# A change to a kernel

A Trainium2 kernel in raw Bass. Each change is traced through the code before it is run; then its result is given, and at the end why.

## The inputs

From the reference program:

~~~python
kernel_name = 'mk_xattn_ffn_d2_seqx_r4_5add20'
~~~

The reference program's inputs, by name, type and shape:

~~~text
x: float32 [4, 512, 256]
ctx_1024: float32 [4, 512, 256]
L0_xattn_W_diff: float32 [256, 256]
L0_xattn_b_diff: float32 [256]
L0_xattn_ln_g: float32 [256]
L0_xattn_ln_b: float32 [256]
L0_xattn_W1: float32 [1024, 256]
L0_xattn_b1: float32 [1024]
L0_xattn_W2: float32 [256, 1024]
L0_xattn_b2: float32 [256]
L0_ffn_W_in: float32 [256, 256]
L0_ffn_b_in: float32 [256]
L0_ffn_W_gate: float32 [256, 8]
L0_ffn_b_gate: float32 [8]
L0_ffn_W1: float32 [8, 256, 1024]
L0_ffn_b1: float32 [8, 1024]
L0_ffn_W2: float32 [8, 1024, 256]
L0_ffn_b2: float32 [8, 256]
L0_ffn_W_out: float32 [256, 256]
L0_ffn_b_out: float32 [256]
L1_xattn_Wq: float32 [256, 256]
L1_xattn_bq: float32 [256]
L1_xattn_Wk: float32 [256, 256]
L1_xattn_bk: float32 [256]
L1_xattn_Wv: float32 [256, 256]
L1_xattn_bv: float32 [256]
L1_xattn_Wo: float32 [256, 256]
L1_xattn_bo: float32 [256]
L1_ffn_w_red: float32 [256, 16]
L1_ffn_wg: float32 [8, 16]
L1_ffn_W1: float32 [8, 256, 512]
L1_ffn_b1: float32 [8, 512]
L1_ffn_W2: float32 [8, 512, 256]
L1_ffn_b2: float32 [8, 256]
~~~

## The kernel

This version passes the check below. Parts that the changes do not touch are left out, as marked.

~~~python
import numpy as np
import concourse.bass as bass
from concourse import mybir
from contextlib import ExitStack
from itertools import islice
F32 = mybir.dt.float32
F32R = mybir.dt.float32r
F16 = mybir.dt.float16
I32 = mybir.dt.int32
U32 = mybir.dt.uint32
ALU = mybir.AluOpType
ACT = mybir.ActivationFunctionType
# ... lines 13 to 36 left out
P_AT = {i: k for k, i in enumerate(P_ORDER)}
# ... lines 38 to 41 left out
    def wait_ge(self, sem, value):
        if value > self.seen.get(sem.name, 0):
            self.eng.wait_ge(sem, value)
            self.seen[sem.name] = value
class Steps:
    def __init__(self, sem):
        self.sem, self.n, self.last = sem, {}, None
# ... lines 49 to 55 left out
        self.mm, self.ev, self.before = (full, use), (out, use), (out, use - 1)
class Ring:
# ... lines 58 to 69 left out
    def rest(self, w):
        assert self.at == self.total, (self.at, self.total)
        for i, (_, _, out) in enumerate(self.banks):
            w.wait_ge(out, self.base[i] + (self.at + len(self.banks) - 1 - i) // len(self.banks))
def weave(*gens):
    gens = [g for g in gens if g is not None]
    while gens:
        for g in list(gens):
            if next(g, gens) is gens:
                gens.remove(g)
def beside(main, *sides, drain=True):
    due = [0.0] * len(sides)
    for _ in main:
        for i, (side, rate) in enumerate(sides):
            due[i] += rate
            while due[i] >= 1:
                due[i] -= 1
                next(side, None)
    for side, _ in sides:
        weave(side if drain else None)
def pause(n):
    for _ in range(n):
        yield
def chain(*gens):
    for g in gens:
        yield from g
def nothing():
    return iter(())
class Zone:
    def __init__(self, nc, start, length):
        self.nc, self.start, self.end, self.at = nc, start, start + length, start
    def __call__(self, name, *shape, dt=F32):
        t = self.nc.alloc_sbuf_tensor_at(name, list(shape), dt, offset=self.at)
        n = 2 if dt == F16 else 4
        for s in shape[1:]:
            n *= s
        self.at += n + (-n) % 32
        assert self.at <= self.end, (name, shape, self.at - self.end)
        return t
def build(nc, a, out):
    ctx = ExitStack()
    with ctx:
        sems = {}
        def sem(name):
            if name not in sems:
                sems[name] = ctx.enter_context(nc.semaphore("s_" + name))
            return sems[name]
        b0 = nc.sbuf_base + (-nc.sbuf_base) % 64
        PZ = Zone(nc, b0, 40 * K)
        WA = Zone(nc, PZ.end, 20 * K)
        SZ = Zone(nc, WA.end, 19 * K)
        MZ = Zone(nc, SZ.end, 128 * K)
        assert MZ.end <= nc.sbuf_usable_end
        X = PZ("X", 128, NT, D)
        ident, identh = PZ("ident", 128, 128), PZ("identh", 128, 128, dt=F16)
        bc_off = PZ.at
        bc = PZ("bc", 128, 7, D)
        bgate = PZ("bgate", 128, E)
        Win_off = PZ.at
        Win = PZ("Win", 128, 2, D)
        bin_off = PZ.at
        bin_ = PZ("bin_", 128, D)
        Wg = PZ("Wg", 128, 2, E)
        Wout_off = PZ.at
        Wout = PZ("Wout", 128, 2, D)
        Wqkv = PZ("Wqkv", 128, 4, 2, D)
        wred, wg8 = PZ("wred", 128, 2, 16), PZ("wg8", 8, 16)
        pp, b1m = PZ("pp", 128, 16), PZ("b1m", 128, 64)
        U, ones = PZ("U", 128, 128), PZ("ones", 128, 128)
        io8, ioj = PZ("io8", 128, E), PZ("ioj", 128, 32)
# ... lines 140 to 146 stand in the diff
        def stats(zone, name, n):
            return zone("st" + name, 128, n, 6), zone("mv" + name, 128, n, 2), zone("ve" + name, 128, n), zone("nt" + name, 128, 4 * n)
        LNZ = Zone(nc, SZ.start + 16 * K, 3 * K)
        lnq, lno = ([stats(LNZ, f"{k}{i}", 4) for i in range(2)] for k in "qo")
        lnx = [stats(LNZ, "x0", 4), stats(LNZ, "x1", 4 * (NB - 1))]
        shx = [of[2] for of in lnx]
        sums = [LNZ(f"sums{i}", 128, 8) for i in range(2)]
        rr8 = [LNZ(f"r{i}", 128, 24) for i in range(2)]
        rinv = [LNZ(f"rinv{i}", 128, 4) for i in range(2)]
        TZ = Zone(nc, LNZ.at, LNZ.end - LNZ.at)
        tv, trash = TZ("tv", 128, 2, NT), TZ("trash", 128, N0)
        WG = TZ("WG", 128, 2, E)
        prow, qrow, qmask = TZ("prow", 128, 8), TZ("qrow", 128, 4), TZ("qmask", 128, 2, E)
        gi0, di0, gi1, di1 = (TZ(n, 128, k) for n, k in (("gi0", N0), ("di0", N0), ("gi1", N1), ("di1", N1)))
        TQ, TC, LQ, LC = (MZ(n, 128, 4, D) for n in ("TQ", "TC", "LQ", "LC"))
        DT = [MZ(f"DT{i}", 128, 2, S) for i in range(2)]
        LT = [MZ(f"LT{i}", 128, 2, S) for i in range(2)]
        ET = [MZ(f"ET{i}", 128, 4, S) for i in range(2)]
        CT = MZ("CT", 128, 4, D)
        vz = Zone(nc, SZ.start, 16 * K)
        VW = [z(f"VW{i}", 128, 4, D + 1) for i, z in enumerate((vz, vz, MZ, MZ))]
        UZ = MZ("UZ", 128, 4, D)
        stage = [MZ.at, MZ.at + 4 * K, MZ.at + 8 * K]
        Q = [MZ(f"Q{i}", 128, 4, D) for i in (1, 2)]
        HT = [MZ("HT0", 128, 2, 2, S, dt=F16)]
        XB = MZ("XB", 128, 4, D)
        Q.insert(0, MZ("Q0", 128, 4, D))
        HT.append(MZ("HT1", 128, 2, 2, S, dt=F16))
        gt_at = MZ.at
        G32 = [MZ(f"G32_{i}", 128, S) for i in range(4)]
        GT = [MZ(f"GT{i}", 128, 2, S, dt=F16) for i in range(8)]
        FZ = Zone(nc, MZ.at, MZ.end - MZ.at)
        gz = Zone(nc, gt_at, 40 * K)
        KVC = [gz(f"KVC{i}", 128, 2, S) for i in range(2)]
        KHL = [gz(f"KHL{i}", 128, 2, S, dt=F32R) for i in range(2)]
        VAB = gz("VAB", 128, 4, NH, 32)
        SR0 = [gz(f"SR0_{i}", 128, CH) for i in range(3)]
        SR = [FZ(f"SR{i}", 128, CH) for i in range(3)]
        SRS = [nc.alloc_sbuf_tensor_at(f"SRs{i}", [128, CH], F32, offset=o) for i, o in enumerate(stage)]
        lgz, top, idxu = FZ("lgz", 128, NT, E), FZ("top", 128, NT, 8), FZ("idxu", 128, NT, 8)
        lnm = [stats(FZ, f"m{i}", 4) for i in range(2)]
        XZ = Zone(nc, SZ.start, 16 * K)
        XN = XZ("XN", 128, 4, D)
        XTH = XZ("XTH", 128, 4, D)
        HL = XZ("HL", 128, 4, 2 * D, dt=F16)
        gt = Zone(nc, SZ.start + 9 * K, 3 * K)
        WT, BT = gt("WT", 128, 4, 128), gt("BT", 128, 2, 128)
        b2m0 = nc.alloc_sbuf_tensor_at("b2m0", [128, E * D], F32, offset=WA.start)
        SRW = [nc.alloc_sbuf_tensor_at(f"SRW{i}", [128, CH], F32, offset=WA.start + 4 * i * K) for i in range(3)]
        SRD = [nc.alloc_sbuf_tensor_at(f"SRD{i}", [128, CH], F32, offset=MZ.start + (64 + 4 * i) * K) for i in range(6, 12)]
        SRD.append(nc.alloc_sbuf_tensor_at("SRD12", [128, CH], F32, offset=FZ.start + 12 * K))
        assert FZ.start + 16 * K <= nc.sbuf_usable_end
        class Experts:
            def __init__(self, L, starts, hc, n, func, b1, b2, te, rings, rows=None):
                self.L, self.hc, self.n, self.func, self.b1, self.b2, self.te = L, hc, n, func, b1, b2, te
                n1, n2 = E * 128, E * D
                def blocks(name, n, os):
                    return [nc.alloc_sbuf_tensor_at(f"{name}{L}_{i}", [128, n], F16, offset=o) for i, o in enumerate(os)]
                self.w1h, self.w1l, self.w2 = (
                    blocks(name, n, [o + 2 * n * i for o in os for i in range(k)])
                    for name, n, os, k in zip(("w1h", "w1l", "w2_"), (n1, n1, 2 * n2), starts, (hc, hc, hc // 2)))
                w2 = [t[:, :].rearrange("p (e x n) -> p e x n", x=2, n=D) for t in self.w2]
                self.w2h, self.w2l = ([t[:, :, i, :] for t in w2] for i in range(2))
                k = hc // 4 * 2 + 1
                width, dt = ((2 * D, F16), (2 * D + 2, F32))[L]
                self.xr = [(rows or rings)(f"xr{L}_{i}", 128, width, dt=dt) for i in range(XR[L])]
                self.xt = [rings(f"xt{L}_{i}", 128, 4, TOK, dt=F16) for i in range(2)]
                self.ob = [rings(f"ob{L}_{i}", 128, D) for i in range(3)]
# ... lines 215 to 231 left out
        class Routing:
            def __init__(self, L, ns, n, small, big, te, gi, di):
# ... lines 234 to 243 left out
                self.Q, self.R = big(f"Qh{L}", 128, ns * 4, 128, dt=F16), big(f"Rh{L}", 128, ns * 4, 128, dt=F16)
# ... lines 245 to 269 left out
        OS = [nc.alloc_sbuf_tensor_at(f"OS{i}", [128, S], F32, offset=o) for i, o in enumerate((Win_off, Wout_off))]
# ... lines 271 to 300 left out
        for name, ids, total in (
# ... lines 302 to 306 left out
            for k, i in enumerate(ids):
# ... lines 308 to 390 left out
                if b == 1:
                    p["gate_weights"]()
            sp1 = chain(sp1, p["split"]("p"))
            m3 = p["mlp"](NB - 1)
            beside(islice(m3, 8), (pres, 1.0), drain=False)
            beside(m3, (pres, 2.0), (sp1, 2.0), drain=False)
            beside(last, (pres, 1.0), (islice(sp1, 21), 1.14), drain=False)
            p["route"](R0)
            weave(islice(sp1, 6))
            ex = p["experts"](E0)
            next(ex)
            weave(islice(sp1, 6))
            weave(islice(ex, 1))
            weave(sp1)
            weave(ex)
            p["combine_begin"]()
            mix = [p["combine"](b) for b in range(NB)]
            for g in mix:
                next(g)
            p["clear"](0)
            weave(mix[0])
            p["norms"]([0])
            beside(chain(*mix[1:]), (p["qprep"](0), QR))
            p["first_loaded"]()
            weave(p["load_v"](0))
            p["clear"](1)
            weave(p["load_v"](1))
            p["norms"]([1, 2, 3])
            m0 = p["maxima"](0)
            beside(islice(m0, 40), (p["qprep"](1), 1.0))
            p["attend_loads"]()
            def gates(bs):
                for b in bs:
                    yield from p["gate"](b)
            tails, down = {}, p["split"]("o")
            for b in range(NB):
                if 1 <= b < NB - 1:
                    p["load_half"](b + 1, 1)
                last = b + 1 == NB
                if last:
                    p["wg_norm"]()
                beside(p["attend"](b, tails),
                       (chain(tails[b - 1] if b else nothing(), p["load_v"](b + 1) if 1 <= b < NB - 1 else nothing(),
                              p["qprep"](b + 2) if b + 2 < NB else nothing(),
                              chain(p["split"]("n"), islice(down, 1), pause(6), islice(down, 4), pause(4), islice(down, 4)) if last else nothing()), 1.0 if b else 1.3),
                       (gates(range(NB - 1)) if last else chain(nothing() if b else m0, p["maxima"](b + 1, b + 2 if b + 2 < NB else None)),
                        1.1 if b else 1.6))
            p["attend_done"]()
            weave(islice(tails[NB - 1], 8))
            beside(chain(tails[NB - 1], gates([NB - 1])), (down, 0.3), drain=False)
            p["route"](R1)
            ex = p["experts"](E1)
            next(ex)
            weave(down)
            weave(ex)
            p["finish"]()
        def sync_program(sync):
            w = Waits(sync)
            n = {}
            bO, M, S2, s2 = ring("o"), ring("M"), ring("S2"), []
            def load(name, o, i):
                n[name] = n.get(name, 0) + 16
                return sync.dma_start(o, i).then_inc(sem("d_" + name), 16)
            def start():
                load("x0", X[:, 0:4, :], xv[0])
                load("c", CT[:, :, :], cv[0])
                load("ident", ident[:, :], a["ident"])
                load("pp", pp[:, :], a["pp"])
# ... lines 459 to 466 stand in the diff
                    w.wait_ge(sem("d_vw"), 16 * (b - 1))
                load(f"ctt{b % 2}", KVC[b % 2][:, :, :], a["ctxT"][b])
            def loads1():
                load("x1", X[:, 4:8, :], xv[1])
                load("x2", X[:, 8:12, :], xv[2])
                load("x3", X[:, 12:16, :], xv[3])
                load("wd", Wqkv[:, ::3, :, :], a["Wqkv"][:, ::3])
            def loads2():
                load("wb", Win[:, :, :], a["Win"])
                load("wb", bin_[:, :], a["L0_ffn_b_in"].partition_broadcast(128))
                load("wb", Wg[:, :, :], a["Wg"])
                load("wb", bgate[:, :], a["L0_ffn_b_gate"].partition_broadcast(128))
                load("wb", U[:, :], a["U"])
                load("wb", io8[:, :], a["io8"])
                load("wb", ioj[:, :], a["ioj"])
                load("wb", Wout[:, :, :], a["Wout"])
                load("wb", b1m[:, :], a["b1m0"])
            def pre(b):
                if b:
                    w.wait_ge(sem("tanh"), b)
                    load("c", CT[:, :, :], cv[b])
                else:
                    start_biases()
                yield from pause(16)
            def kv(b):
                yield from pause(10)
                if b + 2 < NB:
                    kv_load(b + 2)
            def split(tag):
                chunks, ring, turns = splits[tag]
                def fetch(i):
                    if tag == "m" and i == 8:
                        w.wait_ge(sem("h_lo"), NB)
                        w.wait_ge(sem("x1"), NB - 1)
                    if tag == "p" and i == 0:
                        w.wait_ge(*lo_token("m", 12))
                    if tag == "p" and i == 1:
                        w.wait_ge(sem("x1"), NB)
                    if tag == "p" and i == 9:
                        w.wait_ge(*lo_token("m", 13))
                    if tag == "p" and i == 10:
                        w.wait_ge(*lo_token("m", 15))
                    if tag == "p" and i == 14:
                        w.wait_ge(sem("d01"), 1)
                    if tag == "n" and i == 4:
                        w.wait_ge(bO.banks[0][2], bO.base[0] + 4 * (NB - 1))
                    if tag == "o" and i == 4:
                        w.wait_ge(bO.banks[0][2], bO.base[0] + 4 * NB)
                    if turns[i] in turns[:i]:
                        w.wait_ge(*lo_token(tag, i - 1 - turns[i - 1::-1].index(turns[i])))
                    src = chunks[i][0]
                    buf = ring[turns[i]][:, :]
                    load(slot_of[tag, i], shaped(buf, src), src)
                ahead = 10 if tag == "p" else 3 if tag == "m" else 2 if tag == "o" else len(ring)
                if tag == "m":
                    w.wait_ge(sem("x1"), 1)
                if tag == "o":
                    w.wait_ge(*lo_token("n"))
                for i in range(ahead):
                    fetch(i)
                yield
                for i in range(len(chunks)):
                    yield
                    if i + ahead < len(chunks):
                        fetch(i + ahead)
                    yield
            def experts(M):
                yield
# ... lines 535 to 547 left out
            def qprep(b):
# ... lines 549 to 552 left out
                for c in range(2):
                    w.wait_ge(*M.take().ev)
                    load(f"qw{c}", qd[b].rearrange("q p c n -> p q c n")[:, :, c, :], QHL[c][:, :, :].bitcast(F32))
                    if b == 0 and c == 1:
# ... lines 557 to 559 left out
                        for j in range(2):
                            for g, x in enumerate((0, 0, 1)):
# ... lines 562 to 564 left out
            def load_half(b, half):
# ... lines 566 to 572 left out
                for j in range(2):
                    for g, x in enumerate((0, 1, 0)):
# ... lines 575 to 656 left out
        def tensor_program(pe):
# ... lines 658 to 667 left out
            def transpose4(r, tiles):
                k = r.take()
                w.wait_ge(*k.before)
                for i, t in enumerate(tiles):
# ... lines 672 to 714 left out
            def mlp(b):
# ... lines 716 to 718 left out
                for hc in range(8):
# ... lines 720 to 722 left out
                    for n, (wt, i, c) in enumerate(seq):
# ... lines 724 to 728 left out
                for t in range(4):
                    k = Y.take()
                    w.wait_ge(*k.before)
                    for hc in range(8):
# ... lines 733 to 735 left out
                        for n, (i, x) in enumerate(((0, 0), (0, 1), (1, 0))):
# ... lines 737 to 837 left out
            def place(r, b, y):
# ... lines 839 to 843 left out
                for m in range(n):
                    ins = pe.matmul(k.ap[:, 0:128], r.Q[:, m, :], r.R[:, m, :], start=m == 0, stop=m == n - 1)
# ... lines 846 to 862 left out
            def experts(M):
# ... lines 864 to 880 left out
                def up(j):
# ... lines 882 to 885 left out
                    for hc in range(hc_n):
# ... lines 887 to 892 left out
                        for i, (wt, xc) in enumerate(seq):
# ... lines 894 to 965 left out
            def maxima(b, ahead=None):
                for half in range(2):
                    w.wait_ge(*q_loaded(b))
                    w.wait_ge(sem(f"d_ks{b % 2}{half}"), 96 * (b // 2 + 1))
                    for t in range(4):
                        for s in range(4 * half, 4 * half + 4):
# ... lines 972 to 976 left out
                            for j, k in enumerate(ks):
# ... lines 978 to 1090 left out
        def scalar_program(act):
# ... lines 1092 to 1168 left out
            def split(tag):
# ... lines 1170 to 1173 left out
                for i, (_, hi, _) in enumerate(chunks):
# ... lines 1175 to 1341 left out
        def vector_program(v):
# ... lines 1343 to 1359 left out
            def ln_sums(tiles, of, at=0, ready=None):
                for i, t in enumerate(tiles):
# ... lines 1362 to 1401 left out
            def pre(b):
                i, q, r, kp = b % 2, Q[b % 3], rr8[b % 2], XB
# ... lines 1404 to 1422 left out
                    ins = v.tensor_scalar(kp[:, t, :], TC[:, t, :], r[:, 12 + t:13 + t], r[:, t:t + 1], ALU.mult, ALU.add)
                ins.then_inc(*c.up("v"))
                kp_done = c.last
                yield from pause(2 + LL[b] // 2)
                w.wait_ge(*kp_done)
                w.wait_ge(sem("lnq"), b + 1)
                for t in range(4):
                    ins = v.scalar_tensor_tensor(out=TQ[:, t, :], in0=TQ[:, t, :], scalar=r[:, 8 + t:9 + t], in1=kp[:, t, :], op0=ALU.mult, op1=ALU.subtract)
                ins.then_inc(*c.up("dif"))
                yield
                for b2 in range(1, NB):
                    if b2 == 2 and LL[b] == 0:
                        log_difference(b)
                    if b == 0:
                        w.wait_ge(sem(f"d_x{b2}"), 16)
                        ln_sums([X[:, 4 * b2 + t, :] for t in range(4)], lnx[1], 4 * (b2 - 1))
                    if b2 > LL[b]:
                        yield
                if LL[b]:
                    log_difference(b)
                if b == 0:
                    sc = x_scalars(4 * (NB - 1), lnx[1], shx[1])
                    xs.update({b2: sc[4 * (b2 - 1):4 * b2] for b2 in range(1, NB)})
                yield
                for _ in range(4):
                    T.take()
                    yield
            def s_exp(b):
                for mc in range(4):
                    Sx.take()
                    yield
            def rest(b):
                i, q, z = b % 2, Q[b % 3], UZ
                w.wait_ge(sem("d_qb"), 16 * (b + 1))
                for t in range(4):
                    k = Y.take()
                    w.wait_ge(*k.mm)
                    v.reciprocal(rinv[i][:, t:t + 1], k.ap[:, D:D + 1]).then_inc(*c.up("v"))
                    w.wait_ge(*c.last)
                    v.scalar_tensor_tensor(out=q[:, t, :], in0=k.ap[:, 0:D], scalar=rinv[i][:, t:t + 1], in1=q[:, t, :],
                                           op0=ALU.mult, op1=ALU.add).then_inc(k.out, 1)
                    f_done[t] = k.ev
                    if t == 1:
                        yield
                sc = ln_stats([q[:, t, :] for t in range(4)], lnq[i], [f_done[t] for t in range(4)])
                w.wait_ge(sem("h_lo"), b)
                for t in range(4):
                    ins = v.tensor_scalar(z[:, t, :], q[:, t, :], *sc[t], ALU.subtract, ALU.mult)
                ins.then_inc(*c.up("z"))
                yield from pause(1 + RP)
                for cc in range(2):
                    k = T.take()
                    w.wait_ge(*k.mm)
                    v.tensor_scalar(z[:, :, cc * 128:(cc + 1) * 128], k.ap.rearrange("p (t n) -> p t n", t=4), pp[:, cc:cc + 1], pp[:, 2 + cc:3 + cc],
                                    ALU.mult, ALU.add).then_inc(k.out, 1)
                w.wait_ge(*k.ev)
                zc = z[:, :, :].rearrange("p t (c n) -> p c t n", c=2)
                hi, lo = (HT[b % 2][:, i, :, :].rearrange("p c (t n) -> p c t n", t=4) for i in range(2))
                for cc in range(2):
                    ins = v.tensor_copy(hi[:, cc], zc[:, cc])
                ins.then_inc(*c.up("h_hi"))
                w.wait_ge(*c.last)
                for cc in range(2):
                    ins = v.tensor_tensor(lo[:, cc], zc[:, cc], hi[:, cc], ALU.subtract)
                ins.then_inc(*c.up("h_lo"))
                yield
            def mlp(b):
                q = Q[b % 3]
                for hc in range(8):
                    Sx.take()
                    yield
                w.wait_ge(sem("d_fb"), 16 * (b + 1))
                o = []
                for t in range(4):
                    k = Y.take()
                    w.wait_ge(*k.mm)
                    v.scalar_tensor_tensor(out=q[:, t, :], in0=k.ap[:, 0:D], scalar=1.0 / WS, in1=q[:, t, :], op0=ALU.mult, op1=ALU.add).then_inc(k.out, 1)
                    o.append(k.ev)
                    yield
                sc = ln_stats([q[:, t, :] for t in range(4)], lno[b % 2], o)
                for t in range(4):
                    ins = v.scalar_tensor_tensor(out=XB[:, t, :], in0=q[:, t, :], scalar=sc[t][0], in1=lng, op0=ALU.subtract, op1=ALU.mult)
                ins.then_inc(*c.up("v"))
                w.wait_ge(*c.last)
                w.wait_ge(sem("d_xb"), 16 * (b + 1))
                for t in range(4):
                    ins = v.scalar_tensor_tensor(out=X[:, 4 * b + t, :], in0=XB[:, t, :], scalar=sc[t][1], in1=X[:, 4 * b + t, :], op0=ALU.mult, op1=ALU.add)
                ins.then_inc(*c.up("x1"))
                yield
            def kv(b):
                w.wait_ge(sem("d_pp"), 16)
                for cc in range(2):
                    k = Sx.take()
                    w.wait_ge(sem("k_hi"), 2 * b + cc + 1)
                    w.wait_ge(sem(f"d_kw{cc}"), 16 * b)
                    v.scalar_tensor_tensor(out=KHL[cc][:, 1, :], in0=k.ap, scalar=pp[:, 14 + cc:15 + cc], in1=KHL[cc][:, 0, :].bitcast(F32),
                                           op0=ALU.add, op1=ALU.subtract).then_inc(k.out, 1)
# ... lines 1520 to 1526 stand in the diff
                    w.wait_ge(sem("d_vw"), 16 * b)
                    v.tensor_tensor(VAB[:, t, :, 0:16], k.ap[:, 0:D].rearrange("p (h d) -> p h d", d=16), bv.rearrange("p (h d) -> p h d", d=16),
                                    ALU.add).then_inc(k.out, 1)
                    yield
            def split(tag):
                chunks, bufs, turns = splits[tag]
                yield
                for i, (_, hi, lo) in enumerate(chunks):
                    yield
                    if tag == "p":
                        w.wait_ge(*c.last)
                    w.wait_ge(*hi_token(tag, i))
                    v.scalar_tensor_tensor(out=lo, in0=shaped(bufs[turns[i]][:, :], hi), scalar=WS, in1=hi, op0=ALU.mult, op1=ALU.subtract).then_inc(*c.up("w_lo"))
                    yield
            def moe_pre(b):
                sc = ln_stats([X[:, 4 * b + t, :] for t in range(4)], lnm[b % 2], [(sem("x1"), b + 1)] * 4)
                w.wait_ge(sem("x_lo0"), b)
                for t in range(4):
                    ins = v.tensor_scalar(XN[:, t, :], X[:, 4 * b + t, :], *sc[t], ALU.subtract, ALU.mult)
                ins.then_inc(*c.up("xn"))
                yield from pause(MP)
                T.skip(2)
                yield from pause(2 + PL[b])
                w.wait_ge(sem("d_wb"), 9 * 16)
                w.wait_ge(*wg_done[0])
                k = Y.take()
                w.wait_ge(*k.mm)
                v.tensor_tensor(lgz[:, 4 * b:4 * b + 4, :], k.ap[:, 0:4 * E].rearrange("p (t e) -> p t e", e=E),
                                bgate[:, :].unsqueeze(1).to_broadcast([128, 4, E]), ALU.add).then_inc(k.out, 1)
                w.wait_ge(*k.ev)
                for t in range(4 * b, 4 * b + 4):
                    ins = v.max(top[:, t, :], lgz[:, t, :])
                ins.then_inc(*c.up("v"))
                w.wait_ge(*c.last)
                for t in range(4 * b, 4 * b + 4):
                    ins = v.max_index(idxu[:, t, :].bitcast(U32), top[:, t, :], lgz[:, t, :])
                ins.then_inc(*c.up("v"))
                onehot(R0, idxu[:, 4 * b:4 * b + 4, :])
                yield
                for t in range(4):
                    k = Y.take()
                    w.wait_ge(*k.mm)
                    v.tensor_tensor(XN[:, t, :], k.ap[:, 0:D], bin_[:, :], ALU.add).then_inc(k.out, 1)
                    if t % 2:
                        yield
                place(R0, b, Y)
                yield from pause(3)
                if b < NB - 1:
                    placed(R0, b, Y)
                yield
            def gate_weights():
                k = Y.take()
                w.wait_ge(*k.mm)
                w.wait_ge(sem("d_wb"), 9 * 16)
                v.tensor_copy(WG[:, :, :], k.ap[:, 0:2 * E].rearrange("p (c e) -> p c e", c=2))
                v.tensor_tensor(bgate[:, :], k.ap[:, 2 * E:3 * E], bgate[:, :], ALU.add).then_inc(k.out, 1)
                wg_done[0] = k.ev
            def tables():
                k = Y.take()
                pi, sh, lo = (prow[:, i:i + 1] for i in range(3))
                T.skip(2)
                p1, pt = prow[:, 3:4], prow[:, 4:5]
                qe, qk, q0 = (qrow[:, i:i + 1] for i in range(3))
                w.wait_ge(*k.mm)
                w.wait_ge(sem("d_wb"), 9 * 16)
                v.tensor_copy(iotah[:, :], k.ap[:, 0:128]).then_inc(*c.up("v"))
                w.wait_ge(*c.last)
# ... lines 1594 to 1625 left out
            def place(r, b, y):
# ... lines 1627 to 1648 left out
                for s in range(ns):
                    for t in range(4):
                        v.tensor_scalar(r.Q[:, 4 * s + t, :], iotah[:, :], r.qf[:, s, t:t + 1], None, ALU.is_equal, ALU.bypass)
# ... lines 1652 to 1680 left out
            def route(r):
# ... lines 1682 to 1694 left out
                for i, f in enumerate((128, hc, D)):
# ... lines 1696 to 1797 left out
            def norms(bs):
# ... lines 1799 to 1801 left out
                for i, (m, r) in enumerate(sc):
# ... lines 1803 to 1873 left out
                v.tensor_reduce(wgt[:, 16:17], wgt[:, 0:16], AX.X, ALU.add).then_inc(*c.up("v"))
                rsqrt(wgt[:, 16:17], 1, wgt[:, 20:24], parts=E)
                w.wait_ge(*c.last)
                v.tensor_tensor(wgt[:, 17:18], wgt[:, 16:17], wgt[:, 20:21], ALU.mult).then_inc(*c.up("v"))
                w.wait_ge(*c.last)
                v.tensor_scalar(wgt[:, 17:18], wgt[:, 17:18], 1e-4, None, ALU.max, ALU.bypass).then_inc(*c.up("v"))
                w.wait_ge(*c.last)
                v.reciprocal(wgt[:, 18:19], wgt[:, 17:18]).then_inc(*c.up("v"))
                w.wait_ge(*c.last)
                v.tensor_scalar(wgt[:, 32:48], wg8[:, :], wgt[:, 18:19], None, ALU.mult, ALU.bypass).then_inc(*c.up("wgn"))
                k = psum_m.take()
                w.wait_ge(*k.mm)
                v.tensor_copy(wgT[:, :], k.ap[0:16, 0:E]).then_inc(k.out, 1)
            def gate(b):
                sc = ln_stats([X[:, 4 * b + t, :] for t in range(4)], lng1[b % 2], [x3_done[4 * b + t] for t in range(4)])
                w.wait_ge(sem("d_qw1"), 16 * NB)
                w.wait_ge(sem("x_lo1"), b)
                for t in range(4):
                    ins = v.tensor_scalar(XQ[:, t, :], X[:, 4 * b + t, :], *sc[t], ALU.subtract, ALU.mult)
                ins.then_inc(*c.up("xg"))
                yield from pause(GAP)
                for cc in range(2):
                    psum_m.take()
                    yield from pause(GAP)
                psum_m.take()
                yield
                yield from pause(GAP)
                k = psum_m.take()
                yield
                w.wait_ge(*k.mm)
                v.tensor_copy(lgz1[:, 4 * b:4 * b + 4, :], k.ap[:, 0:4 * E].rearrange("p (t e) -> p t e", e=E)).then_inc(k.out, 1)
                w.wait_ge(*k.ev)
                for t in range(4 * b, 4 * b + 4):
                    ins = v.max(top1[:, t, :], lgz1[:, t, :])
                ins.then_inc(*c.up("v"))
                w.wait_ge(*c.last)
                bt = slice(4 * b, 4 * b + 4)
                v.tensor_tensor(exz[:, bt, :], lgz1[:, bt, :], top1[:, bt, 0:1].to_broadcast([128, 4, E]), ALU.subtract).then_inc(*c.up("exz"))
                for t in range(4 * b, 4 * b + 4):
                    ins = v.max_index(idxu1[:, t, :].bitcast(U32), top1[:, t, :], lgz1[:, t, :])
                ins.then_inc(*c.up("v"))
                onehot(R1, idxu1[:, 4 * b:4 * b + 4, :])
                w.wait_ge(sem("ez"), b + 1)
                v.tensor_reduce(scr[:, bt, 0], exz[:, bt, :], AX.X, ALU.add).then_inc(*c.up("v"))
                w.wait_ge(*c.last)
                v.reciprocal(scr[:, bt, 0], scr[:, bt, 0]).then_inc(*c.up("scr"))
                yield from pause(GAP)
                place(R1, b, psum_m)
                yield from pause(GAP)
                if b < NB - 1:
                    placed(R1, b, psum_m)
                yield from pause(GAP)
            order(dict(start=start, kv_load=nop, loads1=nop, loads2=nop, pre=pre, s_exp=s_exp, rest=rest, mlp=mlp, kv=kv, split=split,
                       moe_pre=moe_pre, tables=tables, gate_weights=gate_weights, route=route, experts=experts,
                       combine_begin=combine_begin, combine=combine, first_loaded=nop, clear=nop, norms=norms, qprep=qprep, load_half=nop,
                       load_v=lambda b: pause(1), maxima=maxima, attend_loads=nop, attend=attend, wg_norm=wg_norm, gate=gate,
                       attend_done=nop, finish=nop))
        def pool_program(pool):
            w = Waits(pool)
            Sx, Y = ring("S"), ring("Y")
            vw_done = {}
            def rows4(name):
                return a[name].partition_broadcast(128).unsqueeze(1).to_broadcast([128, 4, D])
            def pre(b):
                yield from pause(14)
                q, x = Q[b % 3], X[:, 4 * b:4 * b + 4, :]
                w.wait_ge(sem("q"), b + 1)
                w.wait_ge(*vw_done[b])
# ... lines 1942 to 1951 stand in the diff
                pool.dma_start(Q[b % 3][:, :, :], rows4("L0_xattn_b2"), accum_op=ALU.add).then_inc(sem("d_fb"), 16)
            def s_exp(b):
                for mc in range(4):
                    Sx.take()
                    yield
            def rest(b):
                Y.skip(4)
                yield from pause(1 + RP)
                if b == NB - 1:
                    add_b2(b)
                yield from pause(2)
            def mlp(b):
                for hc in range(8):
                    w.wait_ge(*Sx.take().ev)
                    pool.tensor_tensor(GT[hc][:, 1, :], G32[hc % 4][:, :], GT[hc][:, 0, :], ALU.subtract).then_inc(sem("g_lo"), 1)
                    yield
                for _ in range(4):
                    Y.skip(1)
                    yield
                yield
            def kv(b):
                for c in range(2):
                    k = Sx.take()
                    w.wait_ge(*k.ev)
                    pool.dma_start(kd[b].rearrange("q p c n -> p q c n")[:, :, c, :], KHL[c][:, :, :].bitcast(F32)).then_inc(sem(f"d_kw{c}"), 16)
                    yield
                for _ in range(4):
                    k = Y.take()
                    yield
                vw_done[b] = k.ev
                for _ in range(4):
                    k = Y.take()
                    yield
                w.wait_ge(sem("va"), 1)
                w.wait_ge(*k.ev)
                pool.dma_start(vd[b], VAB[:, :, :, :]).then_inc(sem("d_vw"), 16)
            def moe_pre(b):
                yield from pause(MP + 2)
                Y.skip(1)
                yield
                for _ in range(2):
                    Y.skip(2)
                    yield
                w.wait_ge(sem("x_hi0"), b + 1)
                pool.tensor_tensor(HL[:, :, D:2 * D], XN[:, :, :], HL[:, :, 0:D], ALU.subtract).then_inc(sem("x_lo0"), 1)
                w.wait_ge(sem("x_lo0"), b + 1)
                pool.dma_start(E0.rows[b * S:b * S + S].rearrange("(t p) d -> p t d", p=128), HL[:, :, :]).then_inc(sem("d_hl0"), 16)
                Y.skip(1)
                yield from pause(3)
                Y.skip(1)
                yield
            def experts(M):
                L, r = M.L, (R0, R1)[M.L]
                eX, eD = ring(f"eX{L}"), ring(f"eD{L}")
                def fetch(j):
                    if L == 0 and j >= XR[0]:
                        w.wait_ge(*eX.take().mm)
                    pool.indirect_dma_start(out=M.xr[j % XR[L]][:, :], out_offset=None, in_=M.rows,
                                            in_offset=bass.IndirectOffsetOnAxis(ap=r.gi[:, j:j + 1].bitcast(U32), axis=0)
                                            ).then_inc(tile_dma("x", L, j)[0], 16)
                def store(j):
                    w.wait_ge(*eD.take().ev if L == 0 else (sem("done"), j + 1))
                    out_rows = bass.IndirectOffsetOnAxis(ap=r.di[:, j:j + 1].bitcast(U32), axis=0)
                    if L == 0:
                        pool.indirect_dma_start(out=M.outs, out_offset=out_rows, in_=M.ob[j % 3][:, :], in_offset=None
                                                ).then_inc(tile_dma("o", L, j)[0], 16)
                    else:
                        pool.indirect_dma_start(out=M.outs, out_offset=out_rows, in_=M.ob[j % 3][:, :], in_offset=None,
                                                bounds_check=NT * P - 1, oob_is_err=False).then_inc(tile_dma("o", L, j)[0], 16)
                w.wait_ge(sem(f"gi{L}"), 1)
                w.wait_ge(sem(f"d_hl{L}"), 16 * NB)
                if L:
                    w.wait_ge(sem("d_hx"), 16 * NB)
                    w.wait_ge(sem("d_hs"), 16 * NB)
                ahead = (4, 6)[L]
                for j in range(ahead):
                    fetch(j)
                yield
                w.wait_ge(sem(f"di{L}"), 1)
                for j in range(M.n):
                    if j + ahead < M.n:
                        fetch(j + ahead)
                    if j:
                        store(j - 1)
                    if L == 0 and j in (4, 10, 16, 22):
                        b = (j - 4) // 6
                        x = X[:, 4 * b:4 * b + 4, :]
                        pool.tensor_tensor(x, x, bout.unsqueeze(1).to_broadcast([128, 4, D]), ALU.add).then_inc(sem("xo"), 1)
                store(M.n - 1)
            def qprep(b):
# ... lines 2042 to 2048 stand in the diff
                    w.wait_ge(sem(f"d_qw{c}"), 16 * (b + 1))
                if b == 3:
                    w.wait_ge(*av_token(31))
                if b == 0:
                    return
                sv = qd[b].rearrange("q (j r b) c n -> j q r (b c) n", j=2, r=16)
                for j in range(2):
                    for g, x in enumerate((0, 0, 1)):
                        r0 = 64 * j + 16 * g
                        pool.dma_start(QS[b % 3][r0:r0 + 16, :, :].bitcast(F32), sv[j, x]).then_inc(sem(f"d_qs{b % 2}"), 16)
            def attend(b, tails):
                tails[b] = pause(24)
                yield from pause(64)
            def gate(b):
                yield from pause(3 * GAP)
                w.wait_ge(sem("x_hi1"), b + 1)
                pool.tensor_tensor(HL1[:, :, D:2 * D], XQ[:, :, :], HL1[:, :, 0:D], ALU.subtract).then_inc(sem("x_lo1"), 1)
                w.wait_ge(sem("x_lo1"), b + 1)
                pool.dma_start(E1.rows[b * S:b * S + S, 0:D].rearrange("(t p) d -> p t d", p=128), HL1[:, :, :].bitcast(F32)).then_inc(sem("d_hl1"), 16)
                yield from pause(4 * GAP + 2)
            order(dict(start=nop, kv_load=nop, loads1=nop, loads2=nop, pre=pre, s_exp=s_exp, rest=rest, mlp=mlp, kv=kv, split=skip_split,
                       moe_pre=moe_pre, tables=lambda: Y.skip(1), gate_weights=lambda: Y.skip(1), route=lambda r: Y.skip(2) if r is R0 else None, experts=experts,
                       combine_begin=nop, combine=lambda b: pause(6), first_loaded=nop, clear=nop, norms=nop, qprep=qprep, load_half=nop,
                       load_v=lambda b: pause(1), maxima=lambda b, ahead=None: pause(66), attend_loads=nop, attend=attend, wg_norm=nop, gate=gate,
                       attend_done=nop, finish=nop))
        block = ctx.enter_context(nc.Block())
        block.sync(sync_program)
        block.gpsimd(pool_program)
        block.scalar(scalar_program)
        block.vector(vector_program)
        block.tensor(tensor_program)
def layouts(v):
    f = np.float32
    c = np.ascontiguousarray
    def kmaj(w, k):
        return c(w.reshape(k, 128, w.shape[-1]).transpose(1, 0, 2))
    def heads(w):
        return w.reshape(-1, 4, 2, 2, 16).transpose(0, 2, 3, 4, 1).reshape(w.shape)
    d = {}
    for n in ("x", "ctx_1024", "L0_xattn_ln_g", "L0_xattn_ln_b", "L0_xattn_b_diff", "L0_xattn_b2", "L0_ffn_b_out",
              "L1_xattn_bo", "L1_xattn_bv", "L0_ffn_b_in", "L0_ffn_b_gate"):
        d[n] = c(v[n])
    d["ident"] = np.eye(128, dtype=f)
    d["U"] = np.triu(np.ones((128, 128), f), 1)
    d["io8"] = np.broadcast_to(np.arange(8, dtype=f), (128, 8)).copy()
    d["ioj"] = np.broadcast_to(np.arange(32, dtype=f), (128, 32)).copy()
    d["WdT"] = kmaj(v["L0_xattn_W_diff"].T, 2)
    d["W1T"] = kmaj(v["L0_xattn_W1"].T, 2)
    d["W2T"] = kmaj(v["L0_xattn_W2"].T, 8)
    pp = np.zeros((128, 16), f)
    pp[:, 0:2] = v["L0_xattn_ln_g"].reshape(2, 128).T
    pp[:, 2:4] = v["L0_xattn_ln_b"].reshape(2, 128).T
    pp[:, 4:12] = v["L0_xattn_b1"].reshape(8, 128).T
    pp[:, 12:14] = heads(v["L1_xattn_bq"]).reshape(2, 128).T
    pp[:, 14:16] = heads(v["L1_xattn_bk"]).reshape(2, 128).T
    d["pp"] = pp
    d["Win"] = kmaj(v["L0_ffn_W_in"], 2)
    d["Wg"] = kmaj(v["L0_ffn_W_gate"], 2)
    d["Wout"] = kmaj(v["L0_ffn_W_out"], 2)
    d["L0_ffn_b2"] = c(v["L0_ffn_b2"])
    d["w1m0"] = c(v["L0_ffn_W1"].reshape(8, 2, 128, H0).transpose(2, 0, 1, 3).reshape(128, -1))
    d["w2m0"] = c(v["L0_ffn_W2"].reshape(8, 8, 128, D).transpose(2, 0, 1, 3).reshape(128, -1))
    d["ctxT"] = c(v["ctx_1024"].reshape(NB, S, 2, 128).transpose(0, 3, 2, 1))
    d["Wqkv"] = c(np.stack([kmaj(w, 2) for w in (heads(v["L1_xattn_Wq"]), heads(v["L1_xattn_Wk"]), v["L1_xattn_Wv"],
                                                  v["L1_xattn_Wo"])], 1))
    d["wred"] = kmaj(v["L1_ffn_w_red"], 2)
    d["L1_ffn_wg"], d["L1_ffn_b2"] = c(v["L1_ffn_wg"]), c(v["L1_ffn_b2"])
# ... lines 2116 to 2131 left out
~~~

## The check

Each version is built for the chip and then run in the instruction-level simulator with its race detector on. The run must end, and the outputs must be finite and agree with the reference within bounds. A version can fail by a data race, a semaphore race, a deadlock, NaN or inf, wrong values, a read of memory that it has not written, or a refusal by the build. The simulator fills memory that was never written with NaN and refuses most reads of bytes that still belong to an earlier tile.

## Change 1, to the kernel above

~~~diff
--- before.py
+++ after.py
@@ -140,7 +140,7 @@
         W1x = [WA(f"W1x_{i}", 128, 2 * H0, dt=F16) for i in range(2)]
         W2x = [WA(f"W2x_{i}", 128, 8 * D, dt=F16) for i in range(2)]
         WdT = WA("WdT", 128, 2, D)
-        lng, lnb, bdiff, b2a, bout, bo, bv = (bc[:, i, :] for i in range(7))
+        lng, bout, bo, bv = (bc[:, i, :] for i in (0, 4, 5, 6))
         ww, d01 = PZ("ww", 128, 3, NT), PZ("d01", 128, NT)
         tei0 = [PZ(f"tei0_{i}", 1, N0) for i in range(3)]
         iotah, uh, oh = (PZ(n, 128, 128, dt=F16) for n in ("iotah", "uh", "oh"))
@@ -459,8 +459,7 @@
                 load("wc", Wqkv[:, 1:3, :, :], a["Wqkv"][:, 1:3])
             def start_biases():
                 load("wa", WdT[:, :, :], a["WdT"])
-                for i, name in enumerate(["L0_xattn_ln_g", "L0_xattn_ln_b", "L0_xattn_b_diff", "L0_xattn_b2", "L0_ffn_b_out",
-                                          "L1_xattn_bo", "L1_xattn_bv"]):
+                for i, name in ((0, "L0_xattn_ln_g"), (4, "L0_ffn_b_out"), (5, "L1_xattn_bo"), (6, "L1_xattn_bv")):
                     load("wp", bc[:, i, :], a[name].partition_broadcast(128))
             def kv_load(b):
                 if b >= 2:
@@ -1520,7 +1519,7 @@
                     yield
                 Y.skip(4)
                 yield from pause(4)
-                w.wait_ge(sem("d_wp"), 7 * 16)
+                w.wait_ge(sem("d_wp"), 4 * 16)
                 for t in range(4):
                     k = Y.take()
                     w.wait_ge(*k.mm)
@@ -1942,10 +1941,10 @@
                 pool.dma_start(q[:, :, :], VW[b][:, :, 0:D], accum_op=ALU.add).then_inc(sem("d_qv"), 16)
                 w.wait_ge(sem("tanh"), b + 1)
                 pool.dma_start(x, rows4("L0_xattn_ln_b"), accum_op=ALU.add).then_inc(sem("d_xb"), 16)
+                w.wait_ge(sem("d_qv"), 16 * (b + 1))
+                pool.dma_start(q[:, :, :], rows4("L0_xattn_b_diff"), accum_op=ALU.add).then_inc(sem("d_qb"), 16)
                 if b:
                     add_b2(b - 1)
-                w.wait_ge(sem("d_qv"), 16 * (b + 1))
-                pool.dma_start(q[:, :, :], rows4("L0_xattn_b_diff"), accum_op=ALU.add).then_inc(sem("d_qb"), 16)
                 yield from pause(2)
             def add_b2(b):
                 w.wait_ge(sem("z"), b + 1)
@@ -2042,7 +2041,7 @@
                 yield from pause(5 + 2 * GAP)
                 x = X[:, 4 * b:4 * b + 4, :]
                 w.wait_ge(sem("xq"), b + 1)
-                w.wait_ge(sem("d_wp"), 7 * 16)
+                w.wait_ge(sem("d_wp"), 4 * 16)
                 pool.tensor_tensor(x, x, bo.unsqueeze(1).to_broadcast([128, 4, D]), ALU.add).then_inc(sem("xbo"), 1)
                 yield from pause(2 * GAP)
                 for c in range(2):
~~~

### Trace

1. Hunks in order.
 - Names: `lnb`, `bdiff`, `b2a` go; `lng, bout, bo, bv` stay as `bc` slots 0, 4, 5, 6.
 - `start_biases`: seven `d_wp` loads become four, into slots 0, 4, 5, 6.
 - Vector `kv`: `d_wp` wait 112 becomes 64.
 - Pool `pre`: the `d_qv` wait and the `b_diff` accumulate (`d_qb`) move ahead of `add_b2(b - 1)` (`z`, `d_fb`, Q).
 - Pool `qprep`: `d_wp` wait 112 becomes 64.

2. Slots. The old unpacking gave lng=0, lnb=1, bdiff=2, b2a=3, bout=4, bo=5, bv=6. The new tuple (0, 4, 5, 6) gives the kept names the same slots. The loads put `L0_xattn_ln_g` in 0, `L0_ffn_b_out` in 4, `L1_xattn_bo` in 5, `L1_xattn_bv` in 6. Each name matches its bias. `bc` keeps its size of 7*D, so no address moves.

3. Does any printed line read slots 1, 2 or 3? The three dropped biases are added by DMA from DRAM: `rows4("L0_xattn_ln_b")`, `rows4("L0_xattn_b_diff")`, `rows4("L0_xattn_b2")`. No printed compute line uses the removed names. `bc_off` may place another tensor there in left-out lines; its bytes cannot be judged from the page.

4. Count of `d_wp`: `start_biases` runs in sync `pre(0)` only (`if b: ... else`). Four loads at 16 give 64. Both printed waits ask for 64, the full total. Several DMAs share the semaphore, and the Trainium skill's DMA page warns that a partial value does not name which DMA landed; at the final total every one has landed. An old 112 remaining would hang, but neither printed wait has it.

5. Readers: vector `kv` reads `bv` after 64; pool `qprep` reads `bo` after 64. Vector `mlp` reads `lng`, and pool `experts` reads `bout`, with no `d_wp` wait of their own. `qprep` comes after the mlp phase, so `lng` leans on an earlier vector `kv`, whose 64 still covers slot 0. Pool's `bout` read follows `d_hl0` at 64, whose DMAs need XN and X from vector after its `kv` wait. Ordered through vector.

6. Pool `pre`, b=0: q>=1, `vw_done[0]`, `d_qv` DMA, tanh>=1, `d_xb` DMA, d_qv>=16, `d_qb` DMA. `if b` is false, so the order is as before. Vector `rest(0)` waits d_qb>=16.

7. b=1: `d_qv` into Q[1], tanh>=2, `d_xb`, d_qv>=32, `d_qb` into Q[1], then `add_b2(0)`: z>=1, and the accumulate into Q[0]. b=3: `d_qb` into Q[0], then `add_b2(2)`: z>=3 into Q[2]. The two accumulates hit different buffers in every trip (b%3 against (b-1)%3). Within Q[b%3], b_diff still follows d_qv>=16(b+1), so two read-modify-writes do not overlap.

8. Deadlock? The wait d_qv>=16(b+1) now stands before the z>=b wait. Its DMA is already issued and needs nothing further. z of b-1 needs d_qb>=16b, issued in `pre(b-1)`. `d_qb(b)` no longer waits for z>=b, so dependencies only loosen; `add_b2` gains only a finished-by-itself DMA. Closed.

9. Was z>=b guarding Q[b%3]? For b=3, Q[0] was used by `mlp(0)`. The `d_qv` accumulate into the same Q[0] already stood ahead of that z wait, and b_diff waits for it. Any earlier reader must be ordered before `d_qv`, which orders it before b_diff as well.

10. Was z>=b guarding the semaphore `d_qb`? Yes: z of b-1 follows vector's d_qb>=16b, so the old increments never overlapped. Now `d_qb(1)` can be issued before vector has passed 16. Could its increments fill that wait while `d_qb(0)` is in flight? Pool first waits d_qv>=32, and `d_qv(1)` was issued after `d_qb(0)`. By the Trainium skill's DMA page, SWDGE posts a +1 on all 16 engines, and each is a strongly ordered write landing after every earlier write of that engine, across queues. Full `d_qv(1)` therefore implies `d_qb(0)` has landed, its 16 included.

11. Would a stricter check object? `d_xb` has a looser shape: vector waits d_xb>=16b in `mlp(b-1)` after its d_fb>=16b, while `d_fb(b-1)` is issued after `d_xb(b)`. So `d_xb(b)` always precedes that wait, and no printed pool wait on `d_xb` separates the two. The kernel passes with it, so same-queue increments in this form are accepted.

12. Consumer of `add_b2`: vector `mlp(b)` waits d_fb>=16(b+1). The b2 accumulate still follows z>=b+1, after `rest` has finished its reads for z. Last trip: `rest(3)` calls `add_b2(3)`, untouched; the `d_fb` order stays 0, 1, 2, 3.

13. Weighing. Slots and counts agree, and the reorder keeps both accumulates ordered. The riskiest change is the early `d_qb` increment; it is closed by `w.wait_ge(sem("d_qv"), 16 * (b + 1))`. What remains is an unseen `d_wp` wait, an unseen use of a dropped name, or a race model stricter than step 11 suggests. A pass is forecast.

Verdict before the run: it passes the check (chance of passing: 86 in 100).

### Result

The version failed with a semaphore race.

~~~text
SemaphoreRace: DVE (I-6569) waits for semaphore $192 s_d_fb >= 48, which can be met by Pool (I-818) (incremented it to 48) and also by Pool (I-832) (incremented it to 64): on hardware the wait may pass after either.
~~~

## Trying a fix

The vector's wait in `mlp(2)`, `s_d_fb >= 48`, can be met by Pool's I-818, `add_b2(2)`, or by I-832, `add_b2(3)`. The latter runs in `rest(3)` after z>=4 only, and likely no vector order puts it after that wait. Before the change `d_qb(3)` was issued after `add_b2(2)`; vector's z=4 follows `d_qb` >= 64, whose strongly ordered increments implied that 48 had landed. Moving `add_b2(b - 1)` below the `d_qb` DMA cut that link. The earlier calls keep one: `add_b2(1)` and `add_b2(2)` follow the full wait on a `d_qv` issued after the preceding `add_b2`. A repair can put `add_b2(3)` after the count of 48. A Pool wait inside `add_b2` does so for every call and keeps the new order.

~~~diff
--- before.py
+++ after.py
@@ -1949,4 +1949,5 @@
             def add_b2(b):
                 w.wait_ge(sem("z"), b + 1)
+                w.wait_ge(sem("d_fb"), 16 * b)
                 pool.dma_start(Q[b % 3][:, :, :], rows4("L0_xattn_b2"), accum_op=ALU.add).then_inc(sem("d_fb"), 16)
             def s_exp(b):
~~~

Each `d_fb` DMA now starts only after all earlier `d_fb` increments are counted, so the increment to 64 is ordered after those that vector's 48 counts. The new wait asks for 0, 16, 32 and 48, each already issued by Pool, so it cannot deadlock; for 0 `Waits` emits nothing. `d_qb` and `d_xb` keep their earlier links. What remains is a second fault hidden by this one, such as a left-out `d_wp` wait. Chance of passing: 90 in 100.

The patched version passed the check.

The run confirms that the race on `s_d_fb` is gone and that no other fault showed; the patched version was not run on a chip. The patch cures the fault: the wait for 48 lets `add_b2(2)` land before `add_b2(3)` is issued. It gives up the overlap of those two. The waits for 16 and 32 repeat what `d_qv` already secures, so a wait before the call in `rest(3)` would likely do; no run tested that.

## Why change 1 failed

An increment that a wait did not count is safe when it is ordered after the wait or after the increments that the wait counted. Before the change, the later `d_qb` DMA on the Pool queue gave the second order: its full count meant that `add_b2(2)` had landed.

The Trainium skill's DMA page shows what is at stake: each of 16 engines posts its own +1. Fast engines can post for both DMAs, so 32 + 16 is reached while a slow engine still owes `Q[2]` its addition. A chip could thus read stale partitions (not run).

The trace in hindsight. Step 12 went wrong: "the `d_fb` order stays 0, 1, 2, 3". It took issue order for completion order and called `add_b2(3)` untouched. Following `w.wait_ge(sem("z"), b + 1)` for b = 3 back to Vector's `w.wait_ge(sem("d_qb"), 16 * (b + 1))` would have shown that the chain still stands, but no longer vouches for `add_b2(2)`.

Step 8's "dependencies only loosen" holds for deadlock, but the loosening itself was never tested for `d_fb`. Step 10 applied the needed test to `d_qb` only; repeated for `d_fb`, it closes pairs 0/1 and 1/2 and leaves 2/3 open. Step 13 inherits the gap when it names the early `d_qb` increment as the riskiest change.

Step 11 inferred from the passing kernel's `d_xb` that "same-queue increments in this form are accepted". The message refuses two same-queue increments of `d_fb`; what separates the `d_xb` DMAs was not established, so nothing followed from it. The order of Vector's `mlp(2)` wait against `rest(3)` is in left-out lines, but the lost separator is printed.

To carry over. When two DMAs on one queue are swapped, list every semaphore whose full count vouched for the one now issued later. For each pair of DMA increments sharing a semaphore where a wait counts the first but not the second and its engine does not already know that the first has landed, including the special last trip, name the wait or drain that proves, before the second is issued, either that the first has landed or that the wait which counts the first has passed.
